# A change to a kernel

A Trainium2 kernel in raw Bass. Each change is traced through the code before it is run; then its result is given, and at the end why.

## The inputs

From the reference program:

~~~python
kernel_name = 'mk_conv_preact_d2_conv_nhwc256_f8c1e7'
~~~

The reference program's inputs, by name, type and shape:

~~~text
x: float32 [1, 128, 256, 256]
L0_conv_ln_w: float32 [128, 256, 256]
L0_conv_ln_b: float32 [128, 256, 256]
L0_conv_wq: float32 [256, 128]
L0_conv_wk: float32 [256, 128]
L0_conv_wv: float32 [256, 128]
L0_conv_wb: float32 [4, 128]
L0_conv_wg_w: float32 [256, 128]
L0_conv_wg_b: float32 [256]
L0_conv_wrep_w: float32 [128, 256]
L0_conv_wrep_b: float32 [128]
L1_conv_nonbatched_bias: float32 [1, 8, 256, 256]
L1_conv_Wq: float32 [256, 256]
L1_conv_Wk: float32 [256, 256]
L1_conv_Wv: float32 [256, 256]
L1_conv_Wg: float32 [256, 256]
L1_conv_gating_bias: float32 [256]
L1_conv_Wo: float32 [256, 256]
L1_conv_bo: float32 [256]
~~~

## The kernel

This version passes the check below. Parts that the changes do not touch are left out, as marked.

~~~python
from contextlib import ExitStack
import concourse.bass as bass
from concourse import mybir
ALU = mybir.AluOpType
# ... lines 5 to 10 stand in the diff
GROUPS = 32
EPS_NORM = 1e-5
def wait(eng, sem, value):
    if isinstance(value, int) and value <= 0:
        return
    eng.wait_ge(sem, value)
def each_row(eng, rows, blk, row):
    n = rows // blk
    row(-1, blk - 1, False, False, True)
    for k in range(blk):
# ... lines 21 to 27 left out
def two_layers(nc, x, ln_w, ln_b, wq0, wk0, wv0, wg0, wb0, wg0_b, wrep, wrep_b,
               pair_bias1, wq1, wk1, wv1, wg1, wg1_b, wo1, bo1, ident, out):
    C, H, W = x.shape
    JT = W // P
    NH0 = wb0.shape[1]
    D0 = wq0.shape[1] // NH0
    NH1 = pair_bias1.shape[0]
    D1 = wq1.shape[1] // NH1
    D = W
    MT = wq0.shape[1] // P
    GS = W // GROUPS
    COUNT = float(C * H * GS)
    SCALE0 = float(D0) ** -0.5
    SCALE1 = float(D1) ** -0.5
    QR = 4
    CH = QR * W
    NCH = H // QR
    PR = 2
    PW = PR * W
    NP = H // PR
    NR1 = C
    BW = 32
    with ExitStack() as ctx:
        def sb(name, shape, dt=F32):
            return ctx.enter_context(nc.sbuf_tensor(name, shape, dt))
        def sem(name):
            return ctx.enter_context(nc.semaphore(name))
        ps = ctx.enter_context(nc.psum_tensor("ps", [P, 8, BANK], F32))
# ... lines 56 to 62 stand in the diff
        wq0_sb, wk0_sb, wv0_sb, wg0_sb = (sb(n, [P, MT * P]) for n in ("wq0_sb", "wk0_sb", "wv0_sb", "wg0_sb"))
        wb0_sb = sb("wb0_sb", [P, BW])
        wrep_sb = sb("wrep_sb", [P, MT, C])
        gb0 = sb("gb0", [P, MT])
        gb1 = sb("gb1", [P, MT])
# ... lines 68 to 73 stand in the diff
        abuf = sb("abuf", [P, 3, 2, CH])
        xa, wa, ba = (abuf[:, a] for a in range(3))
        ya, sq = (sb(n, [P, 2, CH]) for n in ("ya", "sq"))
        prod = sb("prod", [3 * BW, 2, CH])
        sum0 = sb("sum0", [P, 2, CH])
        bias_parts = nc.dram_tensor("bias_parts", [3, NH0, H, W], F32, kind="Internal").ap()
        gsum = sb("gsum", [P, 2, GROUPS])
        gtot = sb("gtot", [P, 2, GROUPS])
        st = sb("st", [P, 8, GROUPS])
        tall = sb("tall", [P, 4])
        mean_r, rstd_r = sb("mean_r", [P, PR, W]), sb("rstd_r", [P, PR, W])
        parts_sb = abuf[:].rearrange("p a n (m t k) -> p a (n m) t k", t=JT, k=W)
        x_in, w_in, b_in, xln, xres, x1 = (
# ... lines 87 to 109 stand in the diff
        a_stored = [sem("a_stored0"), sem("a_stored1")]
        st_step, st_red, st_mm = sem("st_step"), sem("st_red"), sem("st_mm")
        st_var, st_sqrt = sem("st_var"), sem("st_sqrt")
# ... lines 113 to 120 stand in the diff
        c_stored = [sem("c_stored0"), sem("c_stored1")]
        e_loaded = [sem("e_loaded0"), sem("e_loaded1")]
        e_stored = [sem("e_stored0"), sem("e_stored1")]
        def by_pair(a):
            return a.rearrange("c (p r) j -> p c (r j)", r=PR)
        def by_chunk(a):
            return a.rearrange("c (n r) j -> n c (r j)", r=QR)
        x_c, w_c, b_c = by_chunk(x), by_chunk(ln_w), by_chunk(ln_b)
        x_p, w_p, b_p, x1_p = by_pair(x), by_pair(ln_w), by_pair(ln_b), by_pair(x1_dram)
        parts_c = bias_parts.rearrange("a h (n r) j -> n a h (r j)", r=QR)
        x1_l = x1_dram.rearrange("b (t l) d -> b l t d", t=JT)
        out_l = out.rearrange("b (t l) d -> b l t d", t=JT)
        weight_loads = [
            (ident_sb[:], ident), (wq0_sb[:], wq0), (wk0_sb[:], wk0), (wv0_sb[:], wv0), (wg0_sb[:], wg0),
            (wrep_sb[:], wrep.rearrange("(t p) o -> p t o", p=P)),
            (gb0[:], wg0_b), (gb1[:], wg1_b), (rb0[:], wrep_b),
            (wq1_sb[:], wq1.rearrange("(t p) o -> p t o", p=P)),
            (wk1_sb[:], wk1.rearrange("(t p) o -> p t o", p=P)),
            (wv1_sb[:], wv1.rearrange("(t p) o -> p t o", p=P)),
            (wg1_sb[:], wg1.rearrange("(t p) o -> p t o", p=P)),
            (wo1_sb[:], wo1.rearrange("(t p) o -> p t o", p=P)),
        ]
# ... lines 143 to 150 stand in the diff
            sp.wait_ge(consts_set, 1)
            sp.dma_start(wb0_sb[:, 0:NH0], wb0).then_inc(wb0_in, 16)
            def load_chunk(n, par):
                wait(sp, a_mm, n - 1)
                sp.sem_inc(sp_seen, 1)
                wait(sp, a_sum, n * 2)
                sp.dma_start(xa[:, par], x_c[n]).then_inc(a_loaded[par], 16)
                sp.dma_start(wa[:, par], w_c[n]).then_inc(a_loaded[par], 16)
                sp.dma_start(ba[:, par], b_c[n]).then_inc(a_loaded[par], 16)
            def store_products(n, par):
                wait(sp, a_out, n + 1)
                for a in range(3):
                    sp.dma_start(parts_c[n, a], prod[a * BW:a * BW + NH0, par]).then_inc(a_stored[par], 16)
            load_chunk(0, 0)
            load_chunk(1, 1)
            for dst, src in weight_loads:
                sp.dma_start(dst, src).then_inc(weights_in, 16)
# ... lines 168 to 177 left out
            for a in range(3):
                for t in range(JT):
# ... lines 180 to 182 left out
            def load_pair(p, par):
                wait(sp, S0["res"], p - 1)
                sp.dma_start(x_in[:, par], x_p[p]).then_inc(c_loaded[par], 16)
                sp.dma_start(w_in[:, par], w_p[p]).then_inc(c_loaded[par], 16)
                sp.dma_start(b_in[:, par], b_p[p]).then_inc(c_loaded[par], 16)
            def store_pair(p, par):
                wait(sp, S0["fin"], p * 2 + 2)
# ... lines 190 to 201 left out
            def load_row(r, par):
                wait(sp, S1["res"], r - 1)
                sp.dma_start(r_in[:, par], x1_l[r]).then_inc(e_loaded[par], 16)
            def store_row(r, par):
                wait(sp, S1["fin"], r + 1)
                sp.dma_start(out_l[r], y_sb[:, par]).then_inc(e_stored[par], 16)
            for r in range(LAG):
                load_row(r, r % 2)
            with sp.Fori(LAG // 2, NR1 // 2) as i:
                for par in range(2):
                    load_row(i * 2 + par, par)
                    store_row(i * 2 + par - LAG, par)
            for r in range(NR1 - LAG, NR1):
                store_row(r, r % 2)
            for par in range(2):
                sp.wait_ge(e_stored[par], 16 * (NR1 // 2))
        @block.gpsimd
# ... lines 219 to 243 stand in the diff
                wait(pool, S0["sstep"], p * 3)
                nc.gpsimd.tensor_tensor(sqr[:], x1[:, par], x1[:, par], ALU.mult).then_inc(S0["sstep"], 1)
                nc.gpsimd.tensor_tensor(sum1[:, 0], sum1[:, 0], x1[:, par], ALU.add).then_inc(S0["sstep"], 1)
                pool.wait_ge(S0["sstep"], p * 3 + 1)
                nc.gpsimd.tensor_tensor(sum1[:, 1], sum1[:, 1], sqr[:], ALU.add).then_inc(S0["sstep"], 1)
            def residual_pair(i, par):
                p = i * 2 + par
                wait(pool, S0["fin"], p * 2 - 2)
                pool.sem_inc(S0["seen"], 1)
                nc.gpsimd.tensor_scalar(xres[:, par], x_in[:, par], 1.0, rb0[:, 0:1], ALU.mult, ALU.add
                                        ).then_inc(S0["res"], 1)
# ... lines 255 to 265 left out
            mean1 = mean_r[:, 0:1, :].to_broadcast([P, JT, D])
            rstd1 = rstd_r[:, 0:1, :].to_broadcast([P, JT, D])
            def norm_row(i, par):
                r = i * 2 + par
                pool.wait_ge(e_loaded[par], i * 16 + 16)
                wait(pool, S1["xt"], r - 1)
                nc.gpsimd.tensor_tensor(xn[:, par], r_in[:, par], mean1, ALU.subtract).then_inc(S1["nstep"], 1)
                pool.wait_ge(S1["nstep"], r + 1)
                nc.gpsimd.tensor_tensor(xn[:, par], xn[:, par], rstd1, ALU.mult).then_inc(S1["ln"], 1)
            def residual_row(r, par):
                wait(pool, S1["fin"], r - 1)
                nc.gpsimd.tensor_tensor(r_b[:, par], r_in[:, par], bo1_sb[:], ALU.add).then_inc(S1["res"], 1)
            pool.wait_ge(stats_ready[1], 1)
            norm_row(0, 0)
            norm_row(0, 1)
            residual_row(0, 0)
            with pool.Fori(1, NR1 // 2) as i:
                for par in range(2):
                    norm_row(i, par)
                    residual_row(i * 2 + par - 1, 1 - par)
            residual_row(NR1 - 1, 1)
# ... lines 287 to 292 stand in the diff
                pe.wait_ge(a_prod, n + 1)
                for half in range(CH // BANK):
                    cols = slice(half * BANK, (half + 1) * BANK)
                    for a, src in enumerate((ya, wa, ba)):
                        last = mm(psA[par][a * BW:(a + 1) * BW, half, :], wb0_sb[:], src[:, par, cols],
                                  start=True, stop=True)
                last.then_inc(a_mm, 1)
            pe.wait_ge(wb0_in, 16)
            products(0, 0, 0)
            products(1, 0, 1)
            with pe.Fori(1, NCH // 2) as i:
                for par in range(2):
                    products(i * 2 + par, i, par)
            def totals(k):
                pe.wait_ge(st_red, 2 * k + 2)
                mm(ps[:, 4, 0:2 * GROUPS], ones[:], gsum[:].rearrange("p s g -> p (s g)"),
                   start=True, stop=True).then_inc(st_mm, 1)
# ... lines 310 to 315 stand in the diff
                if h == 0:
                    pe.wait_ge(S["qe"], r + 1)
                    pe.wait_ge(S["ke"], r + 1)
# ... lines 319 to 326 stand in the diff
                wait(pe, S["pt"], g - 1)
                for t in range(JT):
                    for u in range(JT):
# ... lines 330 to 357 stand in the diff
                    if nxt and h == 0:
# ... lines 359 to 393 stand in the diff
                                      start=(m == 0), stop=(m == MT - 1))
                        last.then_inc(S0["out"], 1)
            each_row(pe, H, 4, row0)
            totals(1)
# ... lines 398 to 409 stand in the diff
                                                           xn[:, par, t, m * P:(m + 1) * P], ident_sb[:])
# ... lines 411 to 457 stand in the diff
            each_row(pe, NR1, 2, row1)
        @block.scalar
        def _(act):
            def chunk(n, i, par):
                act.wait_ge(a_loaded[par], i * 48 + 48)
                wait(act, a_sum, n * 2)
                nc.scalar.activation(sq[:, par], xa[:, par], ACT.Square).then_inc(a_sq, 1)
                act.wait_ge(a_mm, n + 1)
                wait(act, a_stored[par], i * 48)
                nc.scalar.activation(prod[:, par].rearrange("p (h n) -> p h n", n=BANK), psA[par],
                                     ACT.Copy).then_inc(a_out, 1)
            chunk(0, 0, 0)
            chunk(1, 0, 1)
            with act.Fori(1, NCH // 2) as i:
                for par in range(2):
                    chunk(i * 2 + par, i, par)
            def sqrt_of(col, n, count):
                act.wait_ge(st_var, count)
                nc.scalar.activation(st[:, col, 0:n], st[:, col - 1, 0:n], ACT.Sqrt).then_inc(st_sqrt, 1)
            sqrt_of(1, GROUPS, 1)
            sqrt_of(5, 1, 2)
            act.wait_ge(setup_done, SETUP_OPS)
            def exponentials(S, r, h, nh, par):
# ... lines 481 to 494 stand in the diff
                last.then_inc(S["ge"], 1)
            def row0(b, k, prv, cur, nxt):
                r = b * 4 + k
                par = (k + 1) % 2
                for h in range(NH0):
                    if cur:
# ... lines 501 to 514 stand in the diff
                r = b * 2 + k
                par = (k + 1) % 2
# ... lines 517 to 532 stand in the diff
            nc.vector.memset(sum0[:], 0.0).then_inc(a_sum, 2)
            def chunk(n, i, par):
                dve.wait_ge(a_loaded[par], i * 48 + 48)
                wait(dve, a_mm, n - 1)
                nc.vector.tensor_tensor(ya[:, par], xa[:, par], wa[:, par], ALU.mult).then_inc(a_prod, 1)
                dve.wait_ge(a_sum, n * 2 + 2)
                nc.vector.tensor_tensor(sum0[:, 0], sum0[:, 0], xa[:, par], ALU.add).then_inc(a_sum, 1)
                dve.wait_ge(a_sq, n + 1)
                nc.vector.tensor_tensor(sum0[:, 1], sum0[:, 1], sq[:, par], ALU.add).then_inc(a_sum, 1)
            chunk(0, 0, 0)
# ... lines 543 to 546 left out
            done = [0]
            def then(instruction):
                done[0] += 1
                instruction.then_inc(st_step, 1)
                dve.wait_ge(st_step, done[0])
            v = nc.vector
            mean, ex2, var = st[:, 6, :], st[:, 7, :], st[:, 0, :]
            def inverse_root(col, n, to):
                a, root, t = st[:, col, 0:n], st[:, col + 1, 0:n], st[:, col + 2, 0:n]
                then(v.reciprocal(to, root))
                then(v.tensor_tensor(t, to, to, ALU.mult))
                then(v.tensor_tensor(t, t, a, ALU.mult))
                then(v.tensor_scalar(t, t, -0.5, 1.5, ALU.mult, ALU.add))
                then(v.tensor_tensor(to, to, t, ALU.mult))
            def group_stats(sums, rows, k):
                for s in range(2):
                    v.tensor_reduce(gsum[:, s, :], sums[:, s, :].rearrange("p (r g e) -> p g r e", r=rows, e=GS),
                                    AX.XY, ALU.add).then_inc(st_red, 1)
                dve.wait_ge(st_mm, k + 1)
                then(v.tensor_scalar(st[:, 6:8, :], ps[:, 4, 0:2 * GROUPS].rearrange("p (s g) -> p s g", s=2),
                                     1.0 / COUNT, None, ALU.mult))
                then(v.tensor_tensor(st[:, 3, :], mean, mean, ALU.mult))
                then(v.tensor_tensor(st[:, 3, :], ex2, st[:, 3, :], ALU.subtract))
# ... lines 570 to 572 left out
            v.tensor_scalar(var, st[:, 3, :], EPS_NORM, None, ALU.add).then_inc(st_var, 1)
            dve.wait_ge(st_var, 1)
            dve.wait_ge(st_sqrt, 1)
            gr = gtot[:, 0, :]
            inverse_root(0, GROUPS, gr)
            then(v.tensor_tensor(st[:, 2, :], gr, gr, ALU.mult))
            then(v.tensor_tensor(st[:, 2, :], st[:, 2, :], st[:, 3, :], ALU.mult))
            then(v.tensor_reduce(tall[:, 0:1], st[:, 2, :], AX.X, ALU.add))
            v.tensor_scalar(st[:, 4, 0:1], tall[:, 0:1], 1.0 / GROUPS, EPS_NORM, ALU.mult, ALU.add
# ... lines 582 to 585 left out
            then(v.reciprocal(inverse_root_1, st[:, 5, 0:1]))
            then(v.tensor_tensor(tall[:, 2:3], inverse_root_1, inverse_root_1, ALU.mult))
            then(v.tensor_tensor(tall[:, 2:3], tall[:, 2:3], st[:, 4, 0:1], ALU.mult))
            then(v.tensor_scalar(tall[:, 2:3], tall[:, 2:3], -0.5, 1.5, ALU.mult, ALU.add))
            then(v.tensor_tensor(inverse_root_1, inverse_root_1, tall[:, 2:3], ALU.mult))
            then(v.tensor_scalar(gr, gr, inverse_root_1, None, ALU.mult))
            def spread(r):
                for dst, src in ((mean_r, mean), (rstd_r, gr)):
                    then(v.tensor_copy(dst[:, r, :].rearrange("p (g e) -> p g e", e=GS),
                                       src.unsqueeze(2).to_broadcast([P, GROUPS, GS])))
            for r in range(PR):
                spread(r)
            dve.wait_ge(parts_in, 16 * 3 * JT)
            parts = [parts_sb[:, a].rearrange("p h t k -> p (h t) k") for a in range(3)]
            wide = [P, NH0 * JT, W]
            then(v.tensor_tensor(parts[1], parts[1], mean_r[:, 0:1, :].to_broadcast(wide), ALU.mult))
            then(v.tensor_tensor(parts[0], parts[0], parts[1], ALU.subtract))
            then(v.tensor_tensor(parts[0], parts[0], rstd_r[:, 0:1, :].to_broadcast(wide), ALU.mult))
            flat = [parts_sb[:, a].rearrange("p h t k -> p (h t k)") for a in (0, 2)]
            v.scalar_tensor_tensor(out=nbias0[:].rearrange("p h t k -> p (h t k)"), in0=flat[0], scalar=-1.0,
                                   in1=flat[1], op0=ALU.mult, op1=ALU.subtract).then_inc(bias_ready, 1)
            dve.wait_ge(bias_ready, 1)
            v.tensor_copy(tall[:, 3:4], tall[:, 1:2]).then_inc(stats_ready[0], 1)
            dve.wait_ge(setup_done, SETUP_OPS)
            dve.wait_ge(consts_set, CONSTS)
            def bias_and_max(S, r, h, nh, par, nbias):
                dve.wait_ge(S["s"], r * nh + h + 1)
                dve.sem_inc(S["seen"], 1)
                for t in range(JT):
# ... lines 615 to 652 stand in the diff
                        dve.wait_ge(S0["out"], r)
                        if half == 0:
                            i = b - (k == 0)
                            dve.wait_ge(S0["res"], i * 2 + pair + 1)
                            wait(dve, S0["sstep"], (i * 2 + pair - 1) * 3)
                            wait(dve, c_stored[pair], i * 16)
                        v.tensor_tensor(x1[:, pair, half * W:(half + 1) * W], psJ[1][:, 0, :],
                                        xres[:, pair, half * W:(half + 1) * W], ALU.add).then_inc(S0["fin"], 1)
            each_row(dve, H, 4, row0)
            dve.wait_ge(S0["sstep"], NP * 3)
            group_stats(sum1, PR, 1)
            v.tensor_scalar(var, st[:, 3, :], EPS_NORM, None, ALU.add).then_inc(st_var, 1)
            dve.wait_ge(st_var, 3)
            dve.wait_ge(st_sqrt, 3)
            inverse_root(0, GROUPS, gr)
            spread(0)
# ... lines 669 to 692 stand in the diff
    import concourse.bacc as _bacc
    from concourse import mybir as _mybir
    from concourse.bass_utils import run_bass_kernel_spmd as _run
    def a(name):
        return _np.asarray(inputs[name])
    C, H, W = a("x").shape[1:]
    nh0 = a("L0_conv_wb").shape[0]
    hc0 = a("L0_conv_wq").shape[0]
    given = {
        "x": a("x")[0], "ln_w": a("L0_conv_ln_w"), "ln_b": a("L0_conv_ln_b"),
# ... lines 703 to 719 left out
    args.append(nc.dram_tensor("out_0_dram", (C, H, W), _mybir.dt.float32, kind="ExternalOutput").ap())
    two_layers(nc, *args)
    r = _run(nc, [arrays], core_ids=[0])
    return r.results[0]["out_0_dram"].reshape(1, C, H, W)
~~~

## The check

Each version is built for the chip and then run in the instruction-level simulator with its race detector on. The run must end, and the outputs must be finite and agree with the reference within bounds. A version can fail by a data race, a semaphore race, a deadlock, NaN or inf, wrong values, a read of memory that it has not written, or a refusal by the build. The simulator fills memory that was never written with NaN and refuses most reads of bytes that still belong to an earlier tile. The race detector takes semaphore waits and drains, with what follows from them, as order. Queue order serves between TensorE's matmuls and transposes, except in the row-tile case below; on another engine it does not order a compute instruction's write after an earlier compute instruction's read, whatever the distance. It also counts as data races, when nothing orders them, two engines on one PSUM bank and 32-partition quadrant, reads included; two matmuls from different row tiles of one tiling mode into one bank and quadrant; and two Pool instructions in which different Q7 cores both read or both write the same 16 partitions, the cores being counted from each operand's start partition. A wait on an engine's compute instruction covers its earlier compute instructions. Most reads of SBUF or PSUM bytes last written under another tensor's name are refused, padding included.

## Change 1, to the kernel above

~~~diff
--- before.py
+++ after.py
@@ -5,6 +5,7 @@
 ACT = mybir.ActivationFunctionType
 AX = mybir.AxisListType
 F32 = mybir.dt.float32
+F16 = mybir.dt.float16
 P = 128
 BANK = 512
 BIG = 3.0e38
@@ -56,7 +57,7 @@
         psS = [ps[:, b, :].rearrange("p (t k) -> p t k", t=JT) for b in (0, 1)]
         psT = [ps[:, b, :].rearrange("p (t j) -> p t j", t=JT) for b in (2, 3)]
         psJ = [ps[:, b, :].rearrange("p (t j) -> p t j", t=2) for b in (4, 5)]
-        psO = [ps[:, b, :] for b in (6, 7)]
+        psO = [ps[:, b, :].rearrange("p (m j) -> p m j", m=2) for b in (6, 7)]
         psA = [ps[0:3 * BW, b:b + 2, :] for b in (0, 2)]
         ident_sb = sb("ident_sb", [P, P])
         ones = sb("ones", [P, P])
@@ -68,6 +69,8 @@
         rb0 = sb("rb0", [P, 1])
         wq1_sb, wk1_sb, wv1_sb, wg1_sb, wo1_sb = (
             sb(n, [P, MT, D]) for n in ("wq1_sb", "wk1_sb", "wv1_sb", "wg1_sb", "wo1_sb"))
+        split0 = {n: sb(f"{n}0_parts", [P, 2, MT * P], F16) for n in "qkvg"}
+        split1 = {n: sb(f"{n}1_parts", [P, 2, MT, D], F16) for n in "qkvg"}
         bo1_sb = sb("bo1_sb", [P, JT, D])
         nbias0 = sb("nbias0", [P, NH0, JT, W])
         nbias1 = sb("nbias1", [P, NH1, JT, W])
@@ -87,23 +90,28 @@
             sb(n, [P, 2, PW]) for n in ("x_in", "w_in", "b_in", "xln", "xres", "x1"))
         sqr = sb("sqr", [P, PW])
         sum1 = sb("sum1", [P, 2, PW])
-        q_sb, k_sb, th_sb = (sb(n, [P, 2, MT, W]) for n in ("q_sb", "k_sb", "th_sb"))
-        v0_sb = sb("v0_sb", [P, 2, JT, NH0, D0 + 1])
-        v1_sb = sb("v1_sb", [P, 2, JT, NH1, D1 + 1])
+        xparts = sb("xparts", [P, 2, 2, PW], F16)
+        q_sb, k_sb = (sb(n, [P, 2, 2, MT, W], F16) for n in ("q_sb", "k_sb"))
+        th_sb = sb("th_sb", [P, 2, MT, W])
+        v_sb = sb("v_sb", [P, 2, JT, MT * P])
         p_sb = sb("p_sb", [P, 2, JT, W])
-        pT_sb = sb("pT_sb", [P, 2, JT, W])
+        pT_sb = sb("pT_sb", [P, NH1, JT, W])
         nmax = sb("nmax", [P, 2, 2 * NH1])
-        rinv = sb("rinv", [P, JT, NH1])
-        on_sb = sb("on_sb", [P, JT, MT * P])
+        rsum = sb("rsum", [P, 2, 2 * NH1])
+        rinv = sb("rinv", [P, 2 * NH1])
+        rwide = sb("rwide", [P, JT, MT * P])
+        gr_sb = sb("gr_sb", [P, MT, W])
         og_sb = sb("og_sb", [P, MT, W])
-        r_in, xn, r_b, y_sb = (sb(n, [P, 2, JT, D]) for n in ("r_in", "xn", "r_b", "y_sb"))
-        xnT = sb("xnT", [P, MT, W])
+        r_in, xn, r_b, y_sb = (buf[:, n].rearrange("p (b t d) -> p b t d", b=2, t=JT)
+                               for buf in (ya, sq) for n in range(2))
+        xnT = sb("xnT", [P, 2, MT, W], F16)
         x1_dram = nc.dram_tensor("x1_dram", [C, H, W], F32, kind="Internal").ap()
         sp_seen = sem("sp_seen")
         wb0_in = sem("wb0_in")
         weights_in = sem("weights_in")
         consts_set = sem("consts_set")
         setup_done = sem("setup_done")
+        split_step = sem("split_step")
         a_loaded = [sem("a_loaded0"), sem("a_loaded1")]
         a_prod, a_sum, a_sq = sem("a_prod"), sem("a_sum"), sem("a_sq")
         a_mm, a_out = sem("a_mm"), sem("a_out")
@@ -113,8 +121,8 @@
         parts_in, bias_ready = sem("parts_in"), sem("bias_ready")
         stats_ready = [sem("stats_ready0"), sem("stats_ready1")]
         def layer_sems(n):
-            names = ("s", "t", "av", "q", "k", "v", "g", "ot", "out", "max", "exp", "qe", "ke", "ve", "ge", "pt",
-                     "den", "on", "gate", "fin", "nstep", "ln", "sstep", "res", "xt", "xte", "seen")
+            names = ("s", "t", "av", "q", "k", "v", "g", "r", "out", "max", "exp", "qh", "qe", "kh", "ke", "ve", "ge",
+                     "pt", "den", "wide", "gr", "gate", "fin", "xh", "nstep", "ln", "sstep", "res", "xt", "xte", "seen")
             return {k: sem(f"l{n}_{k}") for k in names}
         S0, S1 = layer_sems(0), layer_sems(1)
         c_loaded = [sem("c_loaded0"), sem("c_loaded1")]
@@ -143,8 +151,8 @@
         weight_loads += [(bo1_sb[:, t, :], bo1.partition_broadcast(P)) for t in range(JT)]
         weight_loads += [(nbias1[:, h], pair_bias1[h].rearrange("(t p) k -> p t k", p=P)) for h in range(NH1)]
         WEIGHTS = 16 * len(weight_loads)
-        CONSTS = 5
-        SETUP_OPS = 3
+        CONSTS = 3
+        SETUP_OPS = 4
         block = ctx.enter_context(nc.Block())
         @block.sync
         def _(sp):
@@ -219,25 +227,41 @@
         def _(pool):
             nc.gpsimd.memset(wb0_sb[:], 0.0).then_inc(consts_set, 1)
             nc.gpsimd.memset(ones[:], 1.0).then_inc(consts_set, 1)
-            nc.gpsimd.memset(v0_sb[:], 2.0).then_inc(consts_set, 1)
-            nc.gpsimd.memset(v1_sb[:], 2.0).then_inc(consts_set, 1)
             nc.gpsimd.memset(sum1[:], 0.0).then_inc(consts_set, 1)
             pool.wait_ge(weights_in, WEIGHTS)
             nc.gpsimd.tensor_scalar(nbias1[:], nbias1[:], -1.0, 0.0, ALU.mult, ALU.add).then_inc(setup_done, 1)
             nc.gpsimd.tensor_scalar(gb0[:], gb0[:], 0.5, 0.0, ALU.mult, ALU.add).then_inc(setup_done, 1)
             nc.gpsimd.tensor_scalar(gb1[:], gb1[:], 0.5, 0.0, ALU.mult, ALU.add).then_inc(setup_done, 1)
+            nc.gpsimd.tensor_scalar(wv0_sb[:], wv0_sb[:], 0.5, 0.0, ALU.mult, ALU.add).then_inc(split_step, 1)
+            nc.gpsimd.tensor_scalar(wv1_sb[:], wv1_sb[:], 0.5, 0.0, ALU.mult, ALU.add).then_inc(split_step, 1)
+            pool.wait_ge(split_step, 2)
+            whole = [(wq0_sb, split0["q"]), (wk0_sb, split0["k"]), (wv0_sb, split0["v"]), (wg0_sb, split0["g"]),
+                     (wq1_sb, split1["q"]), (wk1_sb, split1["k"]), (wv1_sb, split1["v"]), (wg1_sb, split1["g"])]
+            for w, parts in whole:
+                nc.gpsimd.tensor_scalar(parts[:, 0], w[:], 1.0, 0.0, ALU.mult, ALU.add).then_inc(split_step, 1)
+            pool.wait_ge(split_step, 2 + len(whole))
+            for w, parts in whole:
+                last = nc.gpsimd.tensor_tensor(parts[:, 1], w[:], parts[:, 0], ALU.subtract)
+            last.then_inc(setup_done, 1)
             mean, rstd = mean_r[:].rearrange("p r j -> p (r j)"), rstd_r[:].rearrange("p r j -> p (r j)")
             def norm_pair(i, par):
                 p = i * 2 + par
                 pool.wait_ge(c_loaded[par], i * 48 + 48)
                 wait(pool, S0["g"], p * 2 - 2)
                 nc.gpsimd.tensor_tensor(xln[:, par], x_in[:, par], mean, ALU.subtract).then_inc(S0["nstep"], 1)
-                pool.wait_ge(S0["nstep"], p * 3 + 1)
+                pool.wait_ge(S0["nstep"], p * 5 + 1)
                 nc.gpsimd.tensor_tensor(xln[:, par], xln[:, par], rstd, ALU.mult).then_inc(S0["nstep"], 1)
-                pool.wait_ge(S0["nstep"], p * 3 + 2)
+                pool.wait_ge(S0["nstep"], p * 5 + 2)
                 nc.gpsimd.tensor_tensor(xln[:, par], xln[:, par], w_in[:, par], ALU.mult).then_inc(S0["nstep"], 1)
-                pool.wait_ge(S0["nstep"], p * 3 + 3)
-                nc.gpsimd.tensor_tensor(xln[:, par], xln[:, par], b_in[:, par], ALU.add).then_inc(S0["ln"], 1)
+                pool.wait_ge(S0["nstep"], p * 5 + 3)
+                nc.gpsimd.tensor_tensor(xln[:, par], xln[:, par], b_in[:, par], ALU.add).then_inc(S0["nstep"], 1)
+                pool.wait_ge(S0["nstep"], p * 5 + 4)
+                pool.sem_inc(S0["seen"], 1)
+                nc.gpsimd.tensor_scalar(xparts[:, par, 0], xln[:, par], 1.0, 0.0, ALU.mult, ALU.add
+                                        ).then_inc(S0["nstep"], 1)
+                pool.wait_ge(S0["nstep"], p * 5 + 5)
+                nc.gpsimd.tensor_tensor(xparts[:, par, 1], xln[:, par], xparts[:, par, 0], ALU.subtract
+                                        ).then_inc(S0["ln"], 1)
             def sum_pair(i, par):
                 p = i * 2 + par
                 wait(pool, S0["fin"], p * 2 + 2)
@@ -287,6 +311,7 @@
         @block.tensor
         def _(pe):
             mm = nc.tensor.matmul
+            PARTS = ((0, 0), (0, 1), (1, 0))
             def products(n, i, par):
                 wait(pe, a_out, n - 1)
                 pe.wait_ge(a_loaded[par], i * 48 + 48)
@@ -310,6 +335,7 @@
             pe.wait_ge(consts_set, CONSTS)
             totals(0)
             pe.wait_ge(weights_in, WEIGHTS)
+            pe.wait_ge(setup_done, SETUP_OPS)
             pe.wait_ge(bias_ready, 1)
             def scores(S, r, h, nh, d, par):
                 g = r * nh + h
@@ -319,8 +345,9 @@
                 wait(pe, S["exp"], g * 2 - 2)
                 m, lo = h * d // P, h * d % P
                 for t in range(JT):
-                    last = mm(psS[h % 2][:, t, :], q_sb[lo:lo + d, par, m, t * P:(t + 1) * P],
-                              k_sb[lo:lo + d, par, m, :], start=True, stop=True)
+                    for n, (a, b) in enumerate(PARTS):
+                        last = mm(psS[h % 2][:, t, :], q_sb[lo:lo + d, par, a, m, t * P:(t + 1) * P],
+                                  k_sb[lo:lo + d, par, b, m, :], start=(n == 0), stop=(n == 2))
                 last.then_inc(S["s"], 1)
             def turn_probs(S, g, h):
                 pe.wait_ge(S["exp"], g * 2 + 2)
@@ -330,28 +357,34 @@
                         last = nc.tensor.transpose(psT[h % 2][:, u, t * P:(t + 1) * P],
                                                    p_sb[:, h % 2, t, u * P:(u + 1) * P], ident_sb[:])
                 last.then_inc(S["t"], 1)
-            def weigh_values(S, r, h, nh, d, v, par):
-                g = r * nh + h
-                pe.wait_ge(S["pt"], g + 1)
-                if h == 0:
+            def weigh_values(S, r, half, nh, d, par):
+                pe.wait_ge(S["pt"], r * nh + (half + 1) * nh // 2)
+                if half == 0:
                     pe.wait_ge(S["ve"], r + 1)
-                    wait(pe, S["on"], r)
-                for t in range(JT):
-                    for u in range(JT):
-                        last = mm(psO[t][:, h * (d + 1):(h + 1) * (d + 1)], pT_sb[:, h % 2, u, t * P:(t + 1) * P],
-                                  v[:, par, u, h, :], start=(u == 0), stop=(u == JT - 1))
+                    wait(pe, S["gate"], r - 1)
+                for u in range(JT):
+                    for h in range(half * nh // 2, (half + 1) * nh // 2):
+                        m, lo = h * d // P, h * d % P
+                        last = mm(psO[par][lo:lo + d, m, :], v_sb[:, par, u, h * d:(h + 1) * d], pT_sb[:, h, u, :],
+                                  start=(u == 0), stop=(u == JT - 1), skip_group_check=True)
                 last.then_inc(S["av"], 1)
-            def turn_outputs(S, r, bank):
-                pe.wait_ge(S["on"], r + 1)
+            def turn_sums(S, r, bank):
+                pe.wait_ge(S["wide"], r + 1)
                 for m in range(MT):
                     for t in range(JT):
                         last = nc.tensor.transpose(psJ[bank][:, m, t * P:(t + 1) * P],
-                                                   on_sb[:, t, m * P:(m + 1) * P], ident_sb[:])
-                last.then_inc(S["ot"], 1)
+                                                   rwide[:, t, m * P:(m + 1) * P], ident_sb[:])
+                last.then_inc(S["r"], 1)
             def row0(b, k, prv, cur, nxt):
                 r = b * 4 + k
                 k1 = (k + 1) % 4
-                xr = xln[:, k1 // 2, (k1 % 2) * W:(k1 % 2 + 1) * W]
+                xr = [xparts[:, k1 // 2, a, (k1 % 2) * W:(k1 % 2 + 1) * W] for a in range(2)]
+                def project(bank, w):
+                    for m in range(MT):
+                        for n, (a, c) in enumerate(PARTS):
+                            last = mm(psJ[bank][:, m, :], w[:, a, m * P:(m + 1) * P], xr[c],
+                                      start=(n == 0), stop=(n == 2))
+                    return last
                 for h in range(NH0):
                     if cur:
                         scores(S0, r, h, NH0, D0, k % 2)
@@ -359,35 +392,37 @@
                         if k1 % 2 == 0:
                             pe.wait_ge(S0["ln"], (b + (k == 3)) * 2 + k1 // 2 + 1)
                         wait(pe, S0["ge"], r + 1)
-                        for m in range(MT):
-                            last = mm(psJ[0][:, m, :], wq0_sb[:, m * P:(m + 1) * P], xr, start=True, stop=True)
-                        last.then_inc(S0["q"], 1)
+                        project(0, split0["q"]).then_inc(S0["q"], 1)
                     if nxt and h == 1:
+                        if isinstance(r, int) and 0 <= r < 2:
+                            pe.wait_ge(S0["ve"], r + 1)
                         wait(pe, S0["fin"], r - 1)
-                        for m in range(MT):
-                            last = mm(psJ[1][:, m, :], wk0_sb[:, m * P:(m + 1) * P], xr, start=True, stop=True)
-                        last.then_inc(S0["k"], 1)
+                        project(1, split0["k"]).then_inc(S0["k"], 1)
                     if nxt and h == 2:
-                        pe.wait_ge(S0["qe"], r + 2)
+                        pe.wait_ge(S0["ke"], r + 2)
                         for t in range(JT):
-                            last = mm(psJ[0][:, t, :], xr[:, t * P:(t + 1) * P], wv0_sb[:], start=True, stop=True)
+                            for n, (a, c) in enumerate(PARTS):
+                                last = mm(psJ[1][:, t, :], xr[a][:, t * P:(t + 1) * P], split0["v"][:, c, :],
+                                          start=(n == 0), stop=(n == 2))
                         last.then_inc(S0["v"], 1)
                     if nxt and h == 3:
-                        pe.wait_ge(S0["ve"], r + 2)
-                        for m in range(MT):
-                            last = mm(psJ[0][:, m, :], wg0_sb[:, m * P:(m + 1) * P], xr, start=True, stop=True)
-                        last.then_inc(S0["g"], 1)
+                        if prv:
+                            pe.wait_ge(S0["gr"], r)
+                        else:
+                            pe.wait_ge(S0["qe"], r + 2)
+                        project(0, split0["g"]).then_inc(S0["g"], 1)
                     if (cur and h >= 1) or (prv and h == 0):
                         turn_probs(S0, r * NH0 + h - 1, (h - 1) % 2)
-                    if prv and h == 2:
+                    if cur and h == 3:
+                        weigh_values(S0, r, 0, NH0, D0, k % 2)
+                    if prv and h == 1:
+                        weigh_values(S0, r - 1, 1, NH0, D0, (k - 1) % 2)
                         if nxt:
-                            pe.wait_ge(S0["ke"], r + 2)
-                        turn_outputs(S0, r - 1, 1)
-                    if cur and h >= 2:
-                        weigh_values(S0, r, h - 2, NH0, D0, v0_sb, k % 2)
-                    if prv and h < 2:
-                        weigh_values(S0, r - 1, NH0 - 2 + h, NH0, D0, v0_sb, (k - 1) % 2)
+                            pe.wait_ge(S0["qe"], r + 2)
+                        turn_sums(S0, r - 1, 0)
                     if prv and h == 3:
+                        if nxt:
+                            pe.wait_ge(S0["ve"], r + 2)
                         pe.wait_ge(S0["gate"], r)
                         for m in range(MT):
                             last = mm(psJ[1][:, 0, :], wrep_sb[:, m, :], og_sb[:, m, :],
@@ -398,12 +433,19 @@
             def row1(b, k, prv, cur, nxt):
                 r = b * 2 + k
                 par = (k + 1) % 2
+                def project(bank, w):
+                    for m in range(MT):
+                        for c in range(MT):
+                            for n, (a, e) in enumerate(PARTS):
+                                last = mm(psJ[bank][:, m, :], w[:, a, c, m * P:(m + 1) * P], xnT[:, e, c, :],
+                                          start=(c + n == 0), stop=(c == MT - 1 and n == 2))
+                    return last
                 for h in range(NH1):
                     if cur:
                         scores(S1, r, h, NH1, D1, k % 2)
                     if nxt and h == 0:
                         pe.wait_ge(S1["ln"], r + 2)
-                        wait(pe, S1["fin"], r - 1)
+                        wait(pe, S1["ge"], r + 1)
                         for m in range(MT):
                             for t in range(JT):
                                 last = nc.tensor.transpose(psJ[0][:, m, t * P:(t + 1) * P],
@@ -411,47 +453,44 @@
                         last.then_inc(S1["xt"], 1)
                     if nxt and h == 1:
                         pe.wait_ge(S1["xte"], r + 2)
-                        wait(pe, S1["ge"], r + 1)
-                        for m in range(MT):
-                            for c in range(MT):
-                                last = mm(psJ[1][:, m, :], wq1_sb[:, c, m * P:(m + 1) * P], xnT[:, c, :],
-                                          start=(c == 0), stop=(c == MT - 1))
-                        last.then_inc(S1["q"], 1)
+                        if isinstance(r, int) and 0 <= r < 2:
+                            pe.wait_ge(S1["ve"], r + 1)
+                        wait(pe, S1["fin"], r - 1)
+                        project(1, split1["q"]).then_inc(S1["q"], 1)
                     if nxt and h == 2:
-                        for m in range(MT):
-                            for c in range(MT):
-                                last = mm(psJ[0][:, m, :], wk1_sb[:, c, m * P:(m + 1) * P], xnT[:, c, :],
-                                          start=(c == 0), stop=(c == MT - 1))
-                        last.then_inc(S1["k"], 1)
+                        project(0, split1["k"]).then_inc(S1["k"], 1)
                     if nxt and h == 3:
                         pe.wait_ge(S1["qe"], r + 2)
                         for t in range(JT):
                             for c in range(MT):
-                                last = mm(psJ[1][:, t, :], xnT[:, c, t * P:(t + 1) * P], wv1_sb[:, c, :],
-                                          start=(c == 0), stop=(c == MT - 1))
+                                for n, (a, e) in enumerate(PARTS):
+                                    last = mm(psJ[1][:, t, :], xnT[:, a, c, t * P:(t + 1) * P],
+                                              split1["v"][:, e, c, :],
+                                              start=(c + n == 0), stop=(c == MT - 1 and n == 2))
                         last.then_inc(S1["v"], 1)
-                    if nxt and h == 4:
-                        pe.wait_ge(S1["ve"], r + 2)
-                        for m in range(MT):
-                            for c in range(MT):
-                                last = mm(psJ[1][:, m, :], wg1_sb[:, c, m * P:(m + 1) * P], xnT[:, c, :],
-                                          start=(c == 0), stop=(c == MT - 1))
-                        last.then_inc(S1["g"], 1)
+                    if nxt and h == 5:
+                        if prv:
+                            pe.wait_ge(S1["gr"], r)
+                        else:
+                            pe.wait_ge(S1["ke"], r + 2)
+                        project(0, split1["g"]).then_inc(S1["g"], 1)
                     if (cur and h >= 1) or (prv and h == 0):
                         turn_probs(S1, r * NH1 + h - 1, (h - 1) % 2)
                     if prv and h == 3:
                         if nxt:
                             pe.wait_ge(S1["ke"], r + 2)
-                        turn_outputs(S1, r - 1, 0)
-                    if cur and h >= 2:
-                        weigh_values(S1, r, h - 2, NH1, D1, v1_sb, k % 2)
-                    if prv and h < 2:
-                        weigh_values(S1, r - 1, NH1 - 2 + h, NH1, D1, v1_sb, (k - 1) % 2)
-                    if prv and h == 5:
+                        turn_sums(S1, r - 1, 0)
+                    if cur and h == 5:
+                        weigh_values(S1, r, 0, NH1, D1, k % 2)
+                    if prv and h == 1:
+                        weigh_values(S1, r - 1, 1, NH1, D1, (k - 1) % 2)
+                    if prv and h == 6:
+                        if nxt:
+                            pe.wait_ge(S1["ve"], r + 2)
                         pe.wait_ge(S1["gate"], r)
                         for t in range(JT):
                             for m in range(MT):
-                                last = mm(psJ[0][:, t, :], og_sb[:, m, t * P:(t + 1) * P], wo1_sb[:, m, :],
+                                last = mm(psJ[1][:, t, :], og_sb[:, m, t * P:(t + 1) * P], wo1_sb[:, m, :],
                                           start=(m == 0), stop=(m == MT - 1))
                         last.then_inc(S1["out"], 1)
             pe.wait_ge(stats_ready[1], 1)
@@ -481,14 +520,14 @@
                 act.wait_ge(S["max"], r * nh + h + 1)
                 for t in range(JT):
                     nc.scalar.activation(p_sb[:, h % 2, t, :], psS[h % 2][:, t, :], ACT.Exp,
-                                         bias=nmax[:, par, 2 * h + t:2 * h + t + 1], scale=-1.0
-                                         ).then_inc(S["exp"], 1)
+                                         bias=nmax[:, par, 2 * h + t:2 * h + t + 1], scale=-1.0,
+                                         accum_out=rsum[:, par, 2 * h + t:2 * h + t + 1]).then_inc(S["exp"], 1)
             def copy_turned(S, g, h):
                 act.wait_ge(S["t"], g + 1)
-                nc.scalar.activation(pT_sb[:, h % 2], psT[h % 2], ACT.Copy).then_inc(S["pt"], 1)
+                nc.scalar.activation(pT_sb[:, h], psT[h % 2], ACT.Copy).then_inc(S["pt"], 1)
             def gates(S, r, bank, par, half_bias):
                 act.wait_ge(S["g"], r + 1)
-                wait(act, S["gate"], r - 1)
+                wait(act, S["gr"], r - 1)
                 for m in range(MT):
                     last = nc.scalar.activation(th_sb[:, par, m, :], psJ[bank][:, m, :], ACT.Tanh,
                                                 bias=half_bias[:, m:m + 1], scale=0.5)
@@ -501,14 +540,14 @@
                         exponentials(S0, r, h, NH0, k % 2)
                     if nxt and h == 0:
                         act.wait_ge(S0["q"], r + 2)
-                        nc.scalar.activation(q_sb[:, par], psJ[0], ACT.Copy, scale=-SCALE0).then_inc(S0["qe"], 1)
+                        nc.scalar.activation(q_sb[:, par, 0], psJ[0], ACT.Copy, scale=-SCALE0).then_inc(S0["qh"], 1)
                     if nxt and h == 1:
                         act.wait_ge(S0["k"], r + 2)
-                        nc.scalar.activation(k_sb[:, par], psJ[1], ACT.Copy).then_inc(S0["ke"], 1)
+                        nc.scalar.activation(k_sb[:, par, 0], psJ[1], ACT.Copy).then_inc(S0["kh"], 1)
                     if nxt and h == 3:
                         gates(S0, r + 1, 0, par, gb0)
                     if (cur and h >= 1) or (prv and h == 0):
-                        copy_turned(S0, r * NH0 + h - 1, (h - 1) % 2)
+                        copy_turned(S0, r * NH0 + h - 1, (h - 1) % NH0)
             each_row(act, H, 4, row0)
             sqrt_of(1, GROUPS, 3)
             def row1(b, k, prv, cur, nxt):
@@ -517,16 +556,19 @@
                 for h in range(NH1):
                     if cur:
                         exponentials(S1, r, h, NH1, k % 2)
+                    if nxt and h == 0:
+                        act.wait_ge(S1["xt"], r + 2)
+                        nc.scalar.activation(xnT[:, 0], psJ[0], ACT.Copy).then_inc(S1["xh"], 1)
                     if nxt and h == 1:
                         act.wait_ge(S1["q"], r + 2)
-                        nc.scalar.activation(q_sb[:, par], psJ[1], ACT.Copy, scale=-SCALE1).then_inc(S1["qe"], 1)
+                        nc.scalar.activation(q_sb[:, par, 0], psJ[1], ACT.Copy, scale=-SCALE1).then_inc(S1["qh"], 1)
                     if nxt and h == 2:
                         act.wait_ge(S1["k"], r + 2)
-                        nc.scalar.activation(k_sb[:, par], psJ[0], ACT.Copy).then_inc(S1["ke"], 1)
-                    if nxt and h == 4:
-                        gates(S1, r + 1, 1, par, gb1)
+                        nc.scalar.activation(k_sb[:, par, 0], psJ[0], ACT.Copy).then_inc(S1["kh"], 1)
+                    if nxt and h == 5:
+                        gates(S1, r + 1, 0, par, gb1)
                     if (cur and h >= 1) or (prv and h == 0):
-                        copy_turned(S1, r * NH1 + h - 1, (h - 1) % 2)
+                        copy_turned(S1, r * NH1 + h - 1, (h - 1) % NH1)
             each_row(act, NR1, 2, row1)
         @block.vector
         def _(dve):
@@ -615,38 +657,47 @@
                     last = v.tensor_tensor_reduce(psS[h % 2][:, t, :], psS[h % 2][:, t, :], nbias[:, h, t, :], 1.0, BIG,
                                            ALU.add, ALU.min, nmax[:, par, 2 * h + t:2 * h + t + 1])
                 last.then_inc(S["max"], 1)
-            def divide(S, r, nh, d):
-                dve.wait_ge(S["av"], (r + 1) * nh)
-                o = [psO[t][:, 0:nh * (d + 1)].rearrange("p (h e) -> p h e", e=d + 1) for t in range(JT)]
-                for t in range(JT):
-                    v.reciprocal(rinv[:, t, 0:nh], o[t][:, :, d]).then_inc(S["den"], 1)
-                for t in range(JT):
-                    dve.wait_ge(S["den"], r * 2 + 2)
-                    last = v.tensor_tensor(on_sb[:, t, :].rearrange("p (h e) -> p h e", e=d), o[t][:, :, 0:d],
-                                           rinv[:, t, 0:nh].unsqueeze(2).to_broadcast([P, nh, d]), ALU.mult)
-                last.then_inc(S["on"], 1)
+            def invert_sums(S, r, nh, par):
+                dve.wait_ge(S["exp"], (r + 1) * nh * 2)
+                v.reciprocal(rinv[:, 0:nh * JT], rsum[:, par, 0:nh * JT]).then_inc(S["den"], 1)
+                dve.wait_ge(S["den"], r + 1)
+                v.tensor_copy(rwide[:].rearrange("p t (h e) -> p t h e", h=nh),
+                              rinv[:, 0:nh * JT].rearrange("p (h t) -> p t h", t=JT).unsqueeze(3)
+                              .to_broadcast([P, JT, nh, MT * P // nh])).then_inc(S["wide"], 1)
             def apply_gates(S, r, bank, par):
-                dve.wait_ge(S["ot"], r + 1)
+                dve.wait_ge(S["r"], r + 1)
                 dve.wait_ge(S["ge"], r + 1)
-                v.scalar_tensor_tensor(out=og_sb[:].rearrange("p m j -> p (m j)"),
+                v.scalar_tensor_tensor(out=gr_sb[:].rearrange("p m j -> p (m j)"),
                                        in0=th_sb[:, par].rearrange("p m j -> p (m j)"), scalar=1.0,
                                        in1=psJ[bank].rearrange("p m j -> p (m j)"),
-                                       op0=ALU.add, op1=ALU.mult).then_inc(S["gate"], 1)
-            def copy_values(S, r, bank, par, v_sb, d):
+                                       op0=ALU.add, op1=ALU.mult).then_inc(S["gr"], 1)
+                dve.wait_ge(S["av"], (r + 1) * 2)
+                dve.wait_ge(S["gr"], r + 1)
+                v.tensor_tensor(og_sb[:], psO[par], gr_sb[:], ALU.mult).then_inc(S["gate"], 1)
+            def copy_values(S, r, bank, par):
                 dve.wait_ge(S["v"], r + 1)
-                v.tensor_copy(v_sb[:, par, :, :, 0:d], psJ[bank].rearrange("p t (h e) -> p t h e", e=d)
-                              ).then_inc(S["ve"], 1)
+                v.tensor_copy(v_sb[:, par], psJ[bank]).then_inc(S["ve"], 1)
+            def low_part(dst, high, src, scale, done, sem_low, count):
+                dve.wait_ge(done, count)
+                v.scalar_tensor_tensor(out=dst.rearrange("p m j -> p (m j)"), in0=src.rearrange("p m j -> p (m j)"),
+                                       scalar=scale, in1=high.rearrange("p m j -> p (m j)"),
+                                       op0=ALU.mult, op1=ALU.subtract).then_inc(sem_low, 1)
             def row0(b, k, prv, cur, nxt):
                 r = b * 4 + k
+                par = (k + 1) % 2
                 for h in range(NH0):
+                    if prv and h == 1:
+                        invert_sums(S0, r - 1, NH0, par)
                     if prv and h == 2:
-                        divide(S0, r - 1, NH0, D0)
-                    if prv and h == 3:
-                        apply_gates(S0, r - 1, 1, (k - 1) % 2)
+                        apply_gates(S0, r - 1, 0, par)
                     if cur:
                         bias_and_max(S0, r, h, NH0, k % 2, nbias0)
+                    if nxt and h == 0:
+                        low_part(q_sb[:, par, 1], q_sb[:, par, 0], psJ[0], -SCALE0, S0["qh"], S0["qe"], r + 2)
+                    if nxt and h == 1:
+                        low_part(k_sb[:, par, 1], k_sb[:, par, 0], psJ[1], 1.0, S0["kh"], S0["ke"], r + 2)
                     if nxt and h == 2:
-                        copy_values(S0, r + 1, 0, (k + 1) % 2, v0_sb, D0)
+                        copy_values(S0, r + 1, 1, par)
                     if prv and h == 3:
                         kp = (k - 1) % 4
                         pair, half = kp // 2, kp % 2
@@ -669,24 +720,27 @@
             v.tensor_copy(tall[:, 3:4], gr[:, 0:1]).then_inc(stats_ready[1], 1)
             def row1(b, k, prv, cur, nxt):
                 r = b * 2 + k
+                par = (k + 1) % 2
                 for h in range(NH1):
-                    if prv and h == 2:
-                        divide(S1, r - 1, NH1, D1)
+                    if prv and h == 1:
+                        invert_sums(S1, r - 1, NH1, par)
                     if prv and h == 4:
-                        apply_gates(S1, r - 1, 0, (k - 1) % 2)
+                        apply_gates(S1, r - 1, 0, par)
                     if cur:
                         bias_and_max(S1, r, h, NH1, k % 2, nbias1)
                     if nxt and h == 0:
-                        dve.wait_ge(S1["xt"], r + 2)
-                        v.tensor_copy(xnT[:], psJ[0]).then_inc(S1["xte"], 1)
+                        low_part(xnT[:, 1], xnT[:, 0], psJ[0], 1.0, S1["xh"], S1["xte"], r + 2)
+                    if nxt and h == 1:
+                        low_part(q_sb[:, par, 1], q_sb[:, par, 0], psJ[1], -SCALE1, S1["qh"], S1["qe"], r + 2)
+                    if nxt and h == 2:
+                        low_part(k_sb[:, par, 1], k_sb[:, par, 0], psJ[0], 1.0, S1["kh"], S1["ke"], r + 2)
                     if nxt and h == 3:
-                        copy_values(S1, r + 1, 1, (k + 1) % 2, v1_sb, D1)
-                    if prv and h == 5:
-                        par = (k - 1) % 2
+                        copy_values(S1, r + 1, 1, par)
+                    if prv and h == 6:
                         dve.wait_ge(S1["out"], r)
                         dve.wait_ge(S1["res"], r)
                         wait(dve, e_stored[par], (b - (k == 0)) * 16)
-                        v.tensor_tensor(y_sb[:, par], psJ[0], r_b[:, par], ALU.add).then_inc(S1["fin"], 1)
+                        v.tensor_tensor(y_sb[:, par], psJ[1], r_b[:, par], ALU.add).then_inc(S1["fin"], 1)
             each_row(dve, NR1, 2, row1)
 def kernel(**inputs):
     import numpy as _np
~~~

### Trace

1. The hunks in order.
   - `F16` is added.
   - `psO` becomes `[P, 2, 256]` per bank 6/7.
   - `split0`/`split1`, `xparts`, fp16 `q_sb`/`k_sb`, one `v_sb`, `pT_sb` with one slot per head, `rsum`, `rwide`, `gr_sb` and fp16 `xnT` arrive. `r_in, xn, r_b, y_sb` become views of `ya`/`sq`.
   - Semaphores `split_step`, `qh`, `kh`, `xh`, `r`, `wide` and `gr` are added. `CONSTS` goes 5→3, `SETUP_OPS` 3→4.
   - Pool splits the weights and xln. PE uses three-term products, a transposed value product and `turn_sums`. ACT gets `accum_out` and high-part copies. DVE gets `invert_sums`, a new `apply_gates` and `low_part`.

2. Shapes. `psS` needs JT*W = 512, so W=256 and JT=2; heads up to `h == 3` and `h == 6` with MT=2 fit NH0=4, D0=64, NH1=8, D1=32.
   - Space in KiB: constants and layer-0 weights 6.1, layer-1 weights 10, splits 12, `bo1_sb` 2, biases 24, `abuf` 24, `ya`/`sq` 16, `prod` 8, `sum0` 8, statistics 5.5.
   - Then: pair buffers 24, `sqr`+`sum1` 6, `xparts` 4, q/k 8, th 4, v 4, p 4, pT 16, small ones 0.3, `rwide`/`gr_sb`/`og_sb`/`xnT` 8.
   - The total is about 194, and the Trainium skill's SBUF page gives about 208 usable. It fits by some 14 KiB.

3. Setup counts. `consts_set` gets three memsets. `setup_done` gets three ops plus the last subtraction: 4. `split_step` reaches 2 before the splits and 10 before the subtractions, matching `2 + len(whole)`. The halved wv is split only after its wait. PE now waits `setup_done`, so every split tile is written before use; a wait on the last Pool op covers the seven before it. Pool needs only `weights_in`, which SP issues, so no cycle forms.

4. xln splitting. Per pair `nstep` rises by sub, mult, mult, add, high = 5, and the waits use `p * 5 + 1..5`. Can xparts be overwritten early? `wait(pool, S0["g"], p * 2 - 2)` means rows through 2p-3 have passed g, the last projection (h=3). That is pair p-2, the same slot. Pool's own earlier reads of xln are covered too, since PE waited `ln` before g.

5. Accumulation bits. In `weigh_values`, u is outer and h inner, all into one bank. Could one head's start clear another's open sum? Layer 0 half 0 is h=0,1: partitions 0-63 and 64-127, m=0. Half 1 is h=2,3, m=1. Layer 1 half 0 is h=0..3 at 0, 32, 64, 96. The skill's PSUM page makes the zero region bank × quadrants written, so open groups never share one; half 0 is finished before half 1 starts, and clearing leaves data. In `project`, each m group closes before the next opens. All K are 128 there, hence no row tiles differ.

6. psJ[1], layer 0. Row -1: k, then v after `ke`≥1. Row 0: k waits `ve`≥1. Row 1: `fin` 0 is skipped, but `ve`≥2 holds. Row 2: `fin`≥1, and row 1's out waited `ve`≥3. Middle row r: k (`fin` r-1), v (`ke` r+2), out (`ve` r+2, `gate` r). Every reader is waited. Layer 1 has the same chain with q, v, out.

7. psJ[0], layer 0. q waits `ge` r+1; `turn_sums` waits `qe` r+2; g waits `gr` r. `qe` is raised by DVE after `qh`, so the ACT and DVE reads never meet. In the last row `nxt` is false: can `turn_sums` write while ACT's gates still read? Just before it, `turn_probs` at h=1 waits the exp of that row's head 0, which ACT issues after the previous row's gates, so their completion is covered. In the tail row, `wide` follows `gr` on DVE. Layer 1: xt waits `ge`, k waits `xte` (after `xh`), `turn_sums` waits `ke`, g waits `gr`.

8. psO. `weigh_values(r, 0)` waits `gate` r-1, so row r-2, same bank, has been read. DVE reads after `av` = 2(r+1), both halves. This closes.

9. DVE reuse on its own queue. Does program order alone protect `rinv`, `gr_sb` or `og_sb`? `rinv`: DVE waits `r`, which PE raises after `wide`, before the next reciprocal. `gr_sb`/`og_sb`: DVE waits `out`, which follows `gate` and PE's reads. `rwide` likewise by `r`. `rsum` is rewritten by ACT two rows later, after a `max` that DVE raised past `invert_sums`.

10. pT and the others. pT slot h=0 is rewritten after turn (r,0) at PE h=1; its last reader ran in row r-1 at h=3 (h=5 in layer 1). Slots of half 1 are read at h=1, and their next turn comes later on PE. v_sb is rewritten after PE's v, which follows that slot's half 1. `th_sb` waits `gr`. xnT is written after xt, behind the older g on PE.

11. Deadlock, row r of layer 0. DVE: max0, q low, invert, max1, k low, gates (needs PE h=1), max2, v copy, max3, fin. PE h=1 needs `qe` (DVE h=0), `wide` (DVE h=1 start) and pt of row r-1 (ACT h=0). PE h=3 needs `gr` (DVE h=2), `ve` and `gate`. Each request points backwards. Layer 1 places gates at h=4, g at h=5, out at h=6, again backwards.

12. Aliases and arithmetic. Each of `ya[:, n]` and `sq[:, n]` has 1024 elements = 2·2·256, under one tensor name. Layer 1's writers come after `stats_ready[1]` or after SP's `fin` waits, past phase A. rinv ordered (h t) matches column `2 * h + t`; parity (k+1)%2 equals (k-1)%2. wv halved replaces the sum column of 2.0. hi·hi+hi·lo+lo·hi keeps nearly fp32 accuracy. Each DVE op has at most one PSUM input; no fp16 goes to PSUM.

13. Weighing. No place fails. Lines 21 to 27 of `each_row` are left out, but the first block's int rows match the guard `0 <= r < 2`. The riskiest access is the last row's `turn_sums` into psJ[0], closed by `pe.wait_ge(S["exp"], g * 2 + 2)`. The forecast is that the version passes; what remains is builder acceptance of `accum_out` and the fp16 operands.

Verdict before the run: it passes the check (chance of passing: 80 in 100).

### Result

The version passed the check.

## Why change 1 passed

A near version failed with a data race:

~~~text
PsumBankConflict: PSUM bank conflict (core 0): PE WRITE(ps) and the earlier DVE READ(ps) both use PSUM bank 5, partitions 0-31, and nothing orders them: the earlier instruction is DVE instruction #227 and engine PE is only synchronized with DVE instructions through #226.
Prior Instruction I-4285 : DVE TensorCopy wait:S[l0_v]>=1 out=[dt.float32@v_sb_set:[[1024, 128], [1, 512]]] in=[dt.float32@ps_set+2560:[[4096, 128], [1, 512]]]  update:S[l0_ve]++1
[cut]
~~~

From that version to this one:

~~~diff
--- before.py
+++ after.py
@@ -257,4 +257,5 @@
                 nc.gpsimd.tensor_tensor(xln[:, par], xln[:, par], b_in[:, par], ALU.add).then_inc(S0["nstep"], 1)
                 pool.wait_ge(S0["nstep"], p * 5 + 4)
+                pool.sem_inc(S0["seen"], 1)
                 nc.gpsimd.tensor_scalar(xparts[:, par, 0], xln[:, par], 1.0, 0.0, ALU.mult, ALU.add
                                         ).then_inc(S0["nstep"], 1)
@@ -394,4 +395,6 @@
                         project(0, split0["q"]).then_inc(S0["q"], 1)
                     if nxt and h == 1:
+                        if isinstance(r, int) and 0 <= r < 2:
+                            pe.wait_ge(S0["ve"], r + 1)
                         wait(pe, S0["fin"], r - 1)
                         project(1, split0["k"]).then_inc(S0["k"], 1)
@@ -451,4 +454,6 @@
                     if nxt and h == 1:
                         pe.wait_ge(S1["xte"], r + 2)
+                        if isinstance(r, int) and 0 <= r < 2:
+                            pe.wait_ge(S1["ve"], r + 1)
                         wait(pe, S1["fin"], r - 1)
                         project(1, split1["q"]).then_inc(S1["q"], 1)
~~~

The easiest place to break was bank 5, `psJ[1]`, in the first rows. In row -1 PE puts the value projection there and DVE's `copy_values` reads it, raising `ve` to 1. In row 0, at h=1, PE projects k into the same bank, and `wait(pe, S0["fin"], r - 1)` has value -1, so `wait` returns without waiting. By then PE has waited `ke`≥1, which DVE raised before that copy. The added `pe.wait_ge(S0["ve"], r + 1)` supplies `ve`≥1.

The near version lacked that line. Its message names the DVE TensorCopy with `wait:S[l0_v]>=1` and `S[l0_ve]++1`, instruction #227, with PE synchronized only through #226. That is the row-0 value copy; PE's next write to that bank is row 0's k projection, since row -1 at h=3 writes bank 4.

In row 1 the count 0 is skipped as well, but `scores` at h=1 has already waited `exp`≥8, whose last head's max DVE issued after the second copy. So r=0 carries the fault. Layer 1's q projection skips the same `fin` count, but `pe.wait_ge(S1["xte"], r + 2)` stands before it, and DVE raises that count after the earlier value copy; the guard added there repeats an order that already holds.

The rule comes from the message and the Trainium skill's PSUM page: two engines on one bank and quadrant must be ordered.

On a chip. No chip run of this version is shown, and a pass in the simulator leaves that open.

The trace in hindsight. Step 6 decided it: "Row 0: k waits `ve`≥1" is the line the near version lacked. 

Recounted: the space sum is about 193.9 KiB, `nstep` five per pair, `setup_done` 4.

Step 13 ranked the last row's `turn_sums` as riskiest, while the run that failed broke at the bank step 6 had closed.

Among the steps resting on unprinted lines or a guess: step 2 infers the head counts from the `h ==` tests, step 12's "after SP's `fin` waits" needs SP's left-out order, and step 7's "In the last row `nxt` is false" and step 13's "first block's int rows" need the left-out lines of `each_row`. The pass settles the builder doubt over `accum_out` and the fp16 operands.

To carry over. When a change moves a PSUM bank's users to another order, evaluate each count-based wait in the first rows: where it comes to zero or less it vanishes, and some other wait must cover the bank's last reader.
